# A change to a kernel

A Trainium2 kernel in Tile for eight cores. Each change is traced through the code before it is run; then its result is given, and at the end why.

## The inputs

From the reference program:

~~~python
kernel_name = 'mk_seq_preln_d1_jaxref_r8_30e4da'
_drawn_inputs = setup_float32
def setup_float32(seed: int=0):
    np.random.seed(seed)
    _w = jnp.asarray
    def _L0_attn_setup():
        import math
        import jax, jax.numpy as jnp
        import numpy as np
        N_EMBD = 128
        N_HEAD = 16
        HEAD_DIM = N_EMBD // N_HEAD
        key = jax.random.key(0)
        k1, k2, k3, k4, k5 = jax.random.split(key, 5)
        B, T, C = (1, 512, N_EMBD)
        s = 1.0 / math.sqrt(C)
        return {'x': jax.random.normal(k1, (B, T, C), dtype=jnp.float32), 'w_qkv': jax.random.normal(k2, (C, 3 * C), dtype=jnp.float32) * s, 'b_qkv': jnp.zeros((3 * C,), dtype=jnp.float32), 'w_proj': jax.random.normal(k3, (C, C), dtype=jnp.float32) * s, 'b_proj': jnp.zeros((C,), dtype=jnp.float32)}
    _L0_attn_in = _L0_attn_setup()
    def _L0_ffn_setup():
        import jax, jax.numpy as jnp
        import numpy as np
        B, S, D, H, E = (4, 256, 128, 512, 8)
        THRESHOLD = 0.5
        key = jax.random.key(0)
        ks = jax.random.split(key, 7)
        s_in = 1.0 / np.sqrt(D)
        s_h = 1.0 / np.sqrt(H)
        return {'x': jax.random.normal(ks[0], (B, S, D), dtype=jnp.float32), 'Wg': jax.random.uniform(ks[1], (D, E), jnp.float32, -s_in, s_in), 'bg': jax.random.uniform(ks[2], (E,), jnp.float32, -s_in, s_in), 'W1': jax.random.uniform(ks[3], (E, D, H), jnp.float32, -s_in, s_in), 'b1': jax.random.uniform(ks[4], (E, H), jnp.float32, -s_in, s_in), 'W2': jax.random.uniform(ks[5], (E, H, D), jnp.float32, -s_h, s_h), 'b2': jax.random.uniform(ks[6], (E, D), jnp.float32, -s_h, s_h)}
    _L0_ffn_in = _L0_ffn_setup()
    _d = {'L0_attn_x': _L0_attn_in['x'], 'L0_attn_w_qkv': _L0_attn_in['w_qkv'], 'L0_attn_b_qkv': _L0_attn_in['b_qkv'], 'L0_attn_w_proj': _L0_attn_in['w_proj'], 'L0_attn_b_proj': _L0_attn_in['b_proj'], 'L0_ffn_Wg': _L0_ffn_in['Wg'], 'L0_ffn_bg': _L0_ffn_in['bg'], 'L0_ffn_W1': _L0_ffn_in['W1'], 'L0_ffn_b1': _L0_ffn_in['b1'], 'L0_ffn_W2': _L0_ffn_in['W2'], 'L0_ffn_b2': _L0_ffn_in['b2']}
    _x0 = _d['L0_attn_x']
    _d['L0_attn_x'] = jax.random.normal(jax.random.fold_in(jax.random.key(0), 1), (8, 512, 128), dtype=_x0.dtype)
    del _x0
    return _d
def setup_float32(seed=0):
    import zlib
    import numpy as np
    out = dict(_drawn_inputs(seed))
    spreads = {'L0_attn_b_qkv': (0.0, 0.1), 'L0_attn_b_proj': (0.0, 0.1)}
    factors = {}
    for name, (base, spread) in spreads.items():
        noise = np.random.default_rng([zlib.crc32(name.encode()), seed]).standard_normal(out[name].shape)
        drawn = base * np.exp(spread * noise) if base else spread * noise
        out[name] = jnp.asarray(drawn.astype(out[name].dtype))
    for name, factor in factors.items():
        out[name] = (out[name] * factor).astype(out[name].dtype)
    return out
def setup_inputs():
    return {k: jnp.asarray(v).astype(jnp.bfloat16) for k, v in setup_float32(0).items()}
~~~

## The kernel

This version passes the check below.

~~~python
import concourse.bass as bass
import concourse.tile as tile
from concourse import mybir
FP32 = mybir.dt.float32
BF16 = mybir.dt.bfloat16
ALU = mybir.AluOpType
ACT = mybir.ActivationFunctionType
GROUPS = [list(range(8))]
EPS = 1e-5
SCALE = 8.0 ** -0.5
def input_shard_spec():
    return {"L0_attn_x": (("core_a", "core_b", "hbm"), None, None)}
def kernel(tc, ins, outs):
    nc = tc.nc
    out = outs[0][:, :, :]
    x_in = ins["L0_attn_x"][0, :, :]
    w_qkv = ins["L0_attn_w_qkv"]
    b_qkv = ins["L0_attn_b_qkv"][:]
    w_proj = ins["L0_attn_w_proj"]
    b_proj = ins["L0_attn_b_proj"][:]
    Wg, bg = ins["L0_ffn_Wg"][:, :], ins["L0_ffn_bg"][:]
    W1, b1 = ins["L0_ffn_W1"][:, :, :], ins["L0_ffn_b1"][:, :]
    W2, b2 = ins["L0_ffn_W2"][:, :, :], ins["L0_ffn_b2"][:, :]
    with (
        tc.sbuf_pool(name="const", bufs=1) as cp,
        tc.sbuf_pool(name="work", bufs=2) as wp,
        tc.psum_pool(name="ps", bufs=1) as pp,
    ):
        xs = cp.tile([128, 4, 128], BF16, name="xs")
        xv = x_in.rearrange("(b p) c -> p b c", p=128)
        nc.sync.dma_start(out=xs[:, 0:1], in_=xv[:, 0:1])
        nc.sync.dma_start(out=xs[:, 1:4], in_=xv[:, 1:4])
        wr = cp.tile([128, 384], BF16, name="wr")
        rb = cp.tile([128, 384], BF16, name="rb")
        nc.gpsimd.memset(rb[0:1], 0.0)
        nc.scalar.dma_start(out=wr[1:128], in_=w_qkv[1:128, :])
        nc.scalar.dma_start(out=rb[1:128], in_=w_qkv[0:1, :].to_broadcast([127, 384]))
        nc.scalar.dma_start(out=wr[0:1], in_=b_qkv.unsqueeze(0))
        bpb = cp.tile([128, 128], BF16, name="bpb")
        nc.sync.dma_start(out=bpb[:], in_=b_proj.unsqueeze(0).to_broadcast([128, 128]))
        wproj = cp.tile([128, 128], BF16, name="wproj")
        nc.sync.dma_start(out=wproj[:], in_=w_proj[:, :])
        wgr = cp.tile([128, 8], BF16, name="wgr")
        rbg = cp.tile([128, 8], BF16, name="rbg")
        nc.gpsimd.memset(rbg[0:1], 0.0)
        nc.sync.dma_start(out=wgr[1:128], in_=Wg[1:128, :])
        nc.sync.dma_start(out=rbg[1:128], in_=Wg[0:1, :].to_broadcast([127, 8]))
        nc.sync.dma_start(out=wgr[0:1], in_=bg.unsqueeze(0))
        w1r = cp.tile([128, 8, 512], BF16, name="w1r")
        rb1 = cp.tile([128, 8, 512], BF16, name="rb1")
        nc.gpsimd.memset(rb1[0:1], 0.0)
        W1v = W1.rearrange("e d h -> d e h")
        nc.sync.dma_start(out=w1r[1:128], in_=W1v[1:128])
        nc.sync.dma_start(out=rb1[1:128], in_=W1v[0:1].to_broadcast([127, 8, 512]))
        nc.sync.dma_start(out=w1r[0:1], in_=b1.unsqueeze(0))
        w2 = cp.tile([128, 8, 4, 128], BF16, name="w2")
        nc.sync.dma_start(out=w2[:], in_=W2.rearrange("e (p c) d -> p e c d", c=4))
        b2p = cp.tile([128, 1024], BF16, name="b2p")
        nc.gpsimd.memset(b2p[:], 0.0)
        nc.sync.dma_start(out=b2p[0:1], in_=b2.rearrange("e d -> (e d)").unsqueeze(0))
        ident = cp.tile([128, 128], BF16, name="ident")
        nc.gpsimd.memset(ident[:], 0.0)
        nc.gpsimd.affine_select(out=ident[:], in_=ident[:], compare_op=ALU.not_equal, fill=1.0,
                                base=0, pattern=[[-1, 128]], channel_multiplier=1)
        e0 = cp.tile([128, 128], BF16, name="e0")
        nc.gpsimd.memset(e0[:], 0.0)
        nc.gpsimd.memset(e0[0:1], 1.0)
        mhalf = cp.tile([128, 4], FP32, name="mhalf")
        nc.gpsimd.memset(mhalf[:], -0.5)
        dummy = cp.tile([128, 1], FP32, name="dummy")
        nc.scalar.activation(out=dummy[:], in_=mhalf[:, 0:1], func=ACT.Exp)
        wq = cp.tile([128, 4, 4, 32], BF16, name="wq")
        wk = cp.tile([128, 4, 4, 32], BF16, name="wk")
        wv = cp.tile([128, 16, 9], BF16, name="wv")
        nc.gpsimd.memset(wq[:], 0.0)
        nc.gpsimd.memset(wk[:], 0.0)
        nc.gpsimd.memset(wv[:], 0.0)
        def wview(t, lo):
            return t[:, lo:lo + 128].rearrange("p (g i d) -> p g i d", g=4, i=4)
        nc.vector.tensor_tensor(out=wq[:, :, :, 0:8], in0=wview(wr, 0), in1=wview(rb, 0), op=ALU.subtract)
        nc.vector.tensor_tensor(out=wk[:, :, :, 0:8], in0=wview(wr, 128), in1=wview(rb, 128), op=ALU.subtract)
        vv = lambda t: t[:, 256:384].rearrange("p (h d) -> p h d", d=8)
        nc.vector.tensor_tensor(out=wv[:, :, 0:8], in0=vv(wr), in1=vv(rb), op=ALU.subtract)
        nc.vector.memset(wv[0:1, :, 8:9], 1.0)
        wg = cp.tile([128, 8], BF16, name="wg")
        nc.gpsimd.tensor_tensor(out=wg[:], in0=wgr[:], in1=rbg[:], op=ALU.subtract)
        w1 = cp.tile([128, 8, 4, 128], BF16, name="w1")
        for e in range(8):
            nc.gpsimd.tensor_tensor(out=w1[:, e].rearrange("p c j -> p j c"), in0=w1r[:, e].rearrange("p (j c) -> p j c", c=4),
                                    in1=rb1[:, e].rearrange("p (j c) -> p j c", c=4), op=ALU.subtract)
        xn = cp.tile([128, 4, 128], BF16, name="xn")
        nc.gpsimd.memset(xn[:, :, 0:1], 1.0)
        xb = cp.tile([128, 4, 128], FP32, name="xb")
        xnT = cp.tile([128, 4, 128], BF16, name="xnT")
        qT = cp.tile([128, 4, 4, 128], BF16, name="qT")
        kT = cp.tile([128, 4, 4, 128], BF16, name="kT")
        V = cp.tile([128, 4, 16, 9], BF16, name="V")
        def layernorm(src, dst, tag):
            st = wp.tile([128, 6], FP32, name="st", tag="st" + tag)
            mv = wp.tile([128, 2], FP32, name="mv", tag="mv" + tag)
            rs = wp.tile([128, 1], FP32, name="rs", tag="rs" + tag)
            nc.vector.bn_stats(out=st[:], in_=src)
            nc.vector.bn_aggr(out=mv[:], in_=st[:])
            nc.gpsimd.tensor_scalar(out=rs[:], in0=mv[:, 1:2], scalar1=EPS, scalar2=None, op0=ALU.add)
            nc.gpsimd.tensor_tensor(out=rs[:], in0=rs[:], in1=mhalf[:, 0:1], op=ALU.pow)
            nc.vector.tensor_scalar(out=dst, in0=src[:, 1:128], scalar1=mv[:, 0:1], scalar2=rs[:],
                                    op0=ALU.subtract, op1=ALU.mult)
        for b in range(4):
            layernorm(xs[:, b], xn[:, b, 1:128], "1")
            pt = pp.tile([128, 128], BF16, name="pt", tag="m")
            nc.tensor.transpose(pt[:], xn[:, b], ident[:])
            nc.scalar.copy(out=xnT[:, b], in_=pt[:])
            pq = pp.tile([128, 512], FP32, name="pq", tag="h", bufs=2)
            for g in range(4):
                nc.tensor.matmul(pq[:, g * 128:(g + 1) * 128], wq[:, g].rearrange("p i r -> p (i r)"), xnT[:, b], start=True, stop=True)
            nc.vector.tensor_copy(out=qT[:, b], in_=pq[:].rearrange("p (g t) -> p g t", g=4))
            pk = pp.tile([128, 512], FP32, name="pk", tag="h", bufs=2)
            for g in range(4):
                nc.tensor.matmul(pk[:, g * 128:(g + 1) * 128], wk[:, g].rearrange("p i r -> p (i r)"), xnT[:, b], start=True, stop=True)
            nc.scalar.copy(out=kT[:, b], in_=pk[:].rearrange("p (g t) -> p g t", g=4))
            pv = pp.tile([128, 144], FP32, name="pv", tag="m")
            nc.tensor.matmul(pv[:], xnT[:, b], wv[:].rearrange("p h d -> p (h d)"), start=True, stop=True)
            nc.vector.tensor_copy(out=V[:, b].rearrange("p h d -> p (h d)"), in_=pv[:])
        nc.gpsimd.tensor_tensor(out=xb[:], in0=xs[:], in1=bpb[:].unsqueeze(1).to_broadcast([128, 4, 128]), op=ALU.add)
        mine = cp.tile([128, 4, 128], BF16, name="mine")
        x1s = cp.tile([128, 4, 128], FP32, name="x1s")
        xn2 = cp.tile([128, 4, 128], BF16, name="xn2")
        nc.gpsimd.memset(xn2[:, :, 0:1], 1.0)
        def attention(qb):
            po = pp.tile([128, 16, 9], FP32, name="po", tag="o")
            for n, kb in enumerate(range(qb, -1, -1)):
                P = wp.tile([128, 4, 4, 128], BF16, name="P", tag="P", bufs=3)
                for i in range(4):
                    S = pp.tile([128, 4, 128], FP32, name="S", tag="S", bufs=3)
                    for g in range(4):
                        nc.tensor.matmul(S[:, g], kT[32 * i:32 * i + 32, kb, g], qT[32 * i:32 * i + 32, qb, g],
                                         start=True, stop=True)
                    nc.scalar.activation(out=P[:, i], in_=S[:], func=ACT.Exp, scale=SCALE)
                    if kb == qb:
                        nc.gpsimd.affine_select(out=P[:, i], in_=P[:, i], compare_op=ALU.is_ge, fill=0.0, base=0,
                                                pattern=[[0, 4], [1, 128]], channel_multiplier=-1)
                for i in range(4):
                    for g in range(4):
                        h = 4 * g + i
                        nc.tensor.matmul(po[:, h], P[:, i, g], V[:, kb, h], start=(n == 0 and i == 0 and g == 0),
                                         stop=(n == qb), skip_group_check=True)
            rec = wp.tile([128, 16, 1], FP32, name="rec")
            nc.vector.reciprocal(rec[:], po[:, :, 8:9])
            at = wp.tile([128, 16, 8], BF16, name="at")
            nc.vector.tensor_tensor(out=at[:], in0=po[:, :, 0:8], in1=rec[:].to_broadcast([128, 16, 8]), op=ALU.mult)
            return at
        def ffn(qb, at, act_experts):
            pt = pp.tile([128, 128], BF16, name="pt", tag="m")
            nc.tensor.transpose(pt[:], at[:].rearrange("p h d -> p (h d)"), ident[:])
            aT = wp.tile([128, 128], BF16, name="aT")
            nc.vector.tensor_copy(out=aT[:], in_=pt[:])
            pj = pp.tile([128, 128], FP32, name="pj", tag="m")
            nc.tensor.matmul(pj[:], aT[:], wproj[:], start=True, stop=True)
            nc.vector.tensor_tensor(out=x1s[:, qb], in0=pj[:], in1=xb[:, qb], op=ALU.add)
            layernorm(x1s[:, qb], xn2[:, qb, 1:128], "2")
            pt2 = pp.tile([128, 128], BF16, name="pt2", tag="m")
            nc.tensor.transpose(pt2[:], xn2[:, qb], ident[:])
            xT = wp.tile([128, 128], BF16, name="xT")
            nc.vector.tensor_copy(out=xT[:], in_=pt2[:])
            pg = pp.tile([128, 8], FP32, name="pg", tag="m")
            nc.tensor.matmul(pg[:], xT[:], wg[:], start=True, stop=True)
            th = wp.tile([128, 8], FP32, name="th")
            nc.scalar.activation(out=th[:], in_=pg[:], func=ACT.Tanh, scale=0.5)
            pr = wp.tile([128, 8], FP32, name="pr")
            nc.vector.tensor_scalar(out=pr[:], in0=th[:], scalar1=0.5, scalar2=0.5, op0=ALU.mult, op1=ALU.add)
            wt = wp.tile([128, 8], FP32, name="wt")
            nc.vector.scalar_tensor_tensor(out=wt[:], in0=pr[:], scalar=0.5, in1=pr[:], op0=ALU.is_gt, op1=ALU.mult)
            acc = wp.tile([128, 128], FP32, name="acc")
            for half in range(2):
                y = pp.tile([128, 4, 128], FP32, name="y", tag="y")
                nc.tensor.matmul(y[:].rearrange("p e d -> p (e d)"), e0[:], b2p[:, half * 512:(half + 1) * 512],
                                 start=True, stop=False, skip_group_check=True)
                for j in range(4):
                    e = half * 4 + j
                    hp = pp.tile([128, 4, 128], FP32, name="hp", tag="h", bufs=2)
                    for c in range(4):
                        nc.tensor.matmul(hp[:, c], w1[:, e, c], xT[:], start=True, stop=True)
                    hT = wp.tile([128, 4, 128], BF16, name="hT", bufs=3)
                    if e in act_experts:
                        nc.scalar.activation(out=hT[:], in_=hp[:], func=ACT.Relu)
                    else:
                        nc.vector.tensor_scalar_max(hT[:], hp[:], 0.0)
                    for c in range(4):
                        nc.tensor.matmul(y[:, j], hT[:, c], w2[:, e, c], start=False, stop=(c == 3), skip_group_check=True)
                for j in range(4):
                    e = half * 4 + j
                    last = e == 7
                    nc.vector.scalar_tensor_tensor(out=mine[:, qb] if last else acc[:], in0=y[:, j], scalar=wt[:, e:e + 1],
                                                   in1=x1s[:, qb] if e == 0 else acc[:], op0=ALU.mult, op1=ALU.add)
        ats = {}
        for qb in range(4):
            ats[qb] = attention(qb)
            if qb > 0:
                ffn(qb - 1, ats[qb - 1], (1, 4, 6))
        ffn(3, ats[3], (1, 3, 5, 7))
        every = cp.tile([128, 8, 512], BF16, name="every")
        with tc.collective(replica_groups=GROUPS, shared_outs=[every[:]], sems=1) as cc:
            (recv,) = cc.sems
            inc = cc.remote_dma_broadcast_einops(every[:], mine[:].rearrange("p b c -> p (b c)"), remote_sem=recv,
                                                 repeat="R p f -> S p R f")
            cc.wait_inc(recv, inc, acquire=[every[:]])
        ov = out.rearrange("r (b p) c -> p r b c", p=128)
        for r in range(8):
            nc.sync.dma_start(out=ov[:, r], in_=every[:, r].rearrange("p (b c) -> p b c", b=4))
~~~

## The check

Each version is built for the chip and then run in the instruction-level simulator with its race detector on. The run must end, and the outputs must be finite and agree with the reference within bounds. A version can fail by a data race, a semaphore race, a deadlock, NaN or inf, wrong values, a read of memory that it has not written, or a refusal by the build. The simulator fills memory that was never written with NaN and refuses most reads of bytes that still belong to an earlier tile. Tile gives a tile its slot at its first write; tiles of one tag take their slots in the order in which the code first writes them, while other ready work may be reordered; a deadlock over slots is found when the kernel is built. The race detector takes semaphore waits and drains, with what follows from them, as order. Queue order serves between TensorE's matmuls and transposes, except in the row-tile case below; on another engine it does not order a compute instruction's write after an earlier compute instruction's read, whatever the distance. It also counts as data races, when nothing orders them, two engines on one PSUM bank and 32-partition quadrant, reads included; two matmuls from different row tiles of one tiling mode into one bank and quadrant; and two Pool instructions in which different Q7 cores both read or both write the same 16 partitions, the cores being counted from each operand's start partition. A wait on an engine's compute instruction covers its earlier compute instructions. Most reads of SBUF or PSUM bytes last written under another tensor's name are refused, padding included.

## Change 1, to the kernel above

~~~diff
--- before.py
+++ after.py
@@ -3,8 +3,10 @@
 from concourse import mybir
 FP32 = mybir.dt.float32
 BF16 = mybir.dt.bfloat16
+U32 = mybir.dt.uint32
 ALU = mybir.AluOpType
 ACT = mybir.ActivationFunctionType
+ENG = mybir.EngineType
 GROUPS = [list(range(8))]
 EPS = 1e-5
 SCALE = 8.0 ** -0.5
@@ -23,181 +25,353 @@
     W2, b2 = ins["L0_ffn_W2"][:, :, :], ins["L0_ffn_b2"][:, :]
     with (
         tc.sbuf_pool(name="const", bufs=1) as cp,
-        tc.sbuf_pool(name="work", bufs=2) as wp,
         tc.psum_pool(name="ps", bufs=1) as pp,
+        tc.manual_schedule(engines={ENG.PE, ENG.Activation, ENG.DVE, ENG.Pool, ENG.SP}),
     ):
+        V_, G_, A_, P_ = nc.vector, nc.gpsimd, nc.scalar, nc.tensor
         xs = cp.tile([128, 4, 128], BF16, name="xs")
-        xv = x_in.rearrange("(b p) c -> p b c", p=128)
-        nc.sync.dma_start(out=xs[:, 0:1], in_=xv[:, 0:1])
-        nc.sync.dma_start(out=xs[:, 1:4], in_=xv[:, 1:4])
         wr = cp.tile([128, 384], BF16, name="wr")
         rb = cp.tile([128, 384], BF16, name="rb")
-        nc.gpsimd.memset(rb[0:1], 0.0)
-        nc.scalar.dma_start(out=wr[1:128], in_=w_qkv[1:128, :])
-        nc.scalar.dma_start(out=rb[1:128], in_=w_qkv[0:1, :].to_broadcast([127, 384]))
-        nc.scalar.dma_start(out=wr[0:1], in_=b_qkv.unsqueeze(0))
         bpb = cp.tile([128, 128], BF16, name="bpb")
-        nc.sync.dma_start(out=bpb[:], in_=b_proj.unsqueeze(0).to_broadcast([128, 128]))
         wproj = cp.tile([128, 128], BF16, name="wproj")
-        nc.sync.dma_start(out=wproj[:], in_=w_proj[:, :])
-        wgr = cp.tile([128, 8], BF16, name="wgr")
-        rbg = cp.tile([128, 8], BF16, name="rbg")
-        nc.gpsimd.memset(rbg[0:1], 0.0)
-        nc.sync.dma_start(out=wgr[1:128], in_=Wg[1:128, :])
-        nc.sync.dma_start(out=rbg[1:128], in_=Wg[0:1, :].to_broadcast([127, 8]))
-        nc.sync.dma_start(out=wgr[0:1], in_=bg.unsqueeze(0))
+        wg = cp.tile([128, 8], BF16, name="wg")
+        wg0 = cp.tile([128, 8], BF16, name="wg0")
         w1r = cp.tile([128, 8, 512], BF16, name="w1r")
         rb1 = cp.tile([128, 8, 512], BF16, name="rb1")
-        nc.gpsimd.memset(rb1[0:1], 0.0)
-        W1v = W1.rearrange("e d h -> d e h")
-        nc.sync.dma_start(out=w1r[1:128], in_=W1v[1:128])
-        nc.sync.dma_start(out=rb1[1:128], in_=W1v[0:1].to_broadcast([127, 8, 512]))
-        nc.sync.dma_start(out=w1r[0:1], in_=b1.unsqueeze(0))
         w2 = cp.tile([128, 8, 4, 128], BF16, name="w2")
-        nc.sync.dma_start(out=w2[:], in_=W2.rearrange("e (p c) d -> p e c d", c=4))
-        b2p = cp.tile([128, 1024], BF16, name="b2p")
-        nc.gpsimd.memset(b2p[:], 0.0)
-        nc.sync.dma_start(out=b2p[0:1], in_=b2.rearrange("e d -> (e d)").unsqueeze(0))
+        b2s = cp.tile([8, 128], BF16, name="b2s")
+        zt = cp.tile([8, 512], BF16, name="zt")
+        mhalf = cp.tile([128, 4], FP32, name="mhalf")
+        dummy = cp.tile([128, 1], FP32, name="dummy")
         ident = cp.tile([128, 128], BF16, name="ident")
-        nc.gpsimd.memset(ident[:], 0.0)
-        nc.gpsimd.affine_select(out=ident[:], in_=ident[:], compare_op=ALU.not_equal, fill=1.0,
-                                base=0, pattern=[[-1, 128]], channel_multiplier=1)
-        e0 = cp.tile([128, 128], BF16, name="e0")
-        nc.gpsimd.memset(e0[:], 0.0)
-        nc.gpsimd.memset(e0[0:1], 1.0)
-        mhalf = cp.tile([128, 4], FP32, name="mhalf")
-        nc.gpsimd.memset(mhalf[:], -0.5)
-        dummy = cp.tile([128, 1], FP32, name="dummy")
-        nc.scalar.activation(out=dummy[:], in_=mhalf[:, 0:1], func=ACT.Exp)
         wq = cp.tile([128, 4, 4, 32], BF16, name="wq")
         wk = cp.tile([128, 4, 4, 32], BF16, name="wk")
         wv = cp.tile([128, 16, 9], BF16, name="wv")
-        nc.gpsimd.memset(wq[:], 0.0)
-        nc.gpsimd.memset(wk[:], 0.0)
-        nc.gpsimd.memset(wv[:], 0.0)
+        w1 = cp.tile([128, 8, 512], BF16, name="w1")
+        xn = cp.tile([128, 4, 128], BF16, name="xn")
+        xb = cp.tile([128, 4, 128], FP32, name="xb")
+        xnT = [cp.tile([128, 128], BF16, name=f"xnT{b}") for b in range(4)]
+        qT = [cp.tile([128, 4, 128], BF16, name=f"qT{b}") for b in range(4)]
+        kT = [cp.tile([128, 4, 128], BF16, name=f"kT{b}") for b in range(4)]
+        V = [cp.tile([128, 16, 9], BF16, name=f"V{b}") for b in range(4)]
+        PT = {(qb, kb): cp.tile([128, 4, 4, 128], BF16, name=f"P{qb}{kb}") for qb in range(4) for kb in range(qb + 1)}
+        at = [cp.tile([128, 16, 8], BF16, name=f"at{b}") for b in range(4)]
+        x1s = [cp.tile([128, 128], FP32, name=f"x1s{b}") for b in range(4)]
+        xn2 = [cp.tile([128, 128], BF16, name=f"xn2{b}") for b in range(4)]
+        xT = [cp.tile([128, 128], BF16, name=f"xT{b}") for b in range(4)]
+        wt = [cp.tile([128, 8], BF16, name=f"wt{b}") for b in range(4)]
+        wT = [cp.tile([8, 128], BF16, name=f"wT{b}") for b in range(4)]
+        wB = [cp.tile([128, 8, 128], BF16, name=f"wB{b}") for b in range(4)]
+        mine = cp.tile([128, 4, 128], BF16, name="mine")
+        xv = x_in.rearrange("(b p) c -> p b c", p=128)
+        W1v = W1.rearrange("e d h -> d e h")
+        W2v = W2.rearrange("e (p c) d -> p e c d", c=4)
+        sy = nc.sync
+        sy.dma_start(out=xs[:, 0:1], in_=xv[:, 0:1])
+        A_.dma_start(out=wr[1:128], in_=w_qkv[1:128, :])
+        sy.dma_start(out=rb[1:128], in_=w_qkv[0:1, :].to_broadcast([127, 384]))
+        A_.dma_start(out=wr[0:1], in_=b_qkv.unsqueeze(0))
+        sy.dma_start(out=xs[:, 1:4], in_=xv[:, 1:4])
+        sy.dma_start(out=bpb[:], in_=b_proj.unsqueeze(0).to_broadcast([128, 128]))
+        sy.dma_start(out=wproj[:], in_=w_proj[:, :])
+        sy.dma_start(out=w1r[0:1], in_=b1.unsqueeze(0))
+        sy.dma_start(out=w1r[1:128, 0:4], in_=W1v[1:128, 0:4])
+        sy.dma_start(out=rb1[1:128, 0:4], in_=W1v[0:1, 0:4].to_broadcast([127, 4, 512]))
+        sy.dma_start(out=wg[1:128], in_=Wg[1:128, :])
+        sy.dma_start(out=wg[0:1], in_=bg.unsqueeze(0))
+        sy.dma_start(out=wg0[:], in_=Wg[0:1, :].to_broadcast([128, 8]))
+        V_.memset(zt[:].bitcast(U32), 0)
+        sy.dma_start(out=rb1[0:1], in_=zt[:])
+        sy.dma_start(out=w2[:, 0:4], in_=W2v[:, 0:4])
+        sy.dma_start(out=w1r[1:128, 4:8], in_=W1v[1:128, 4:8])
+        sy.dma_start(out=rb1[1:128, 4:8], in_=W1v[0:1, 4:8].to_broadcast([127, 4, 512]))
+        sy.dma_start(out=b2s[:], in_=b2[:, :])
+        sy.dma_start(out=w2[:, 4:8], in_=W2v[:, 4:8])
+        V_.memset(wq[:].bitcast(U32), 0)
+        V_.memset(wk[:].bitcast(U32), 0)
+        V_.memset(wv[:], 0.0)
+        V_.memset(wv[0:1, :, 8:9], 1.0)
+        V_.memset(rb[0:1].bitcast(U32), 0)
+        G_.memset(mhalf[:], -0.5)
+        A_.activation(out=dummy[:], in_=mhalf[:, 0:1], func=ACT.Exp)
+        G_.memset(ident[:], 0.0)
+        G_.affine_select(out=ident[:], in_=ident[:], compare_op=ALU.not_equal, fill=1.0,
+                         base=0, pattern=[[-1, 128]], channel_multiplier=1)
+        G_.memset(xn[:, :, 0:1], 1.0)
+        class Sched:
+            LAT = {"PE": {"PE": 0.0, "ACT": 0.19, "DVE": 0.19, "Pool": 0.2},
+                   "ACT": {"PE": 0.17, "ACT": 0.13, "DVE": 0.16, "Pool": 0.18},
+                   "DVE": {"PE": 0.17, "ACT": 0.17, "DVE": 0.13, "Pool": 0.17},
+                   "Pool": {"PE": 0.17, "ACT": 0.17, "DVE": 0.1, "Pool": 0.1}}
+            def __init__(self):
+                self.ops = {}
+                self.banks = {"S": 1, "h": 2, "y": 1, "m": 1}
+            def add(self, name, eng, dur, deps, fn, take=None, give=None, at=0.0, prio=0.0, mode=0):
+                assert name not in self.ops, name
+                self.ops[name] = dict(name=name, eng=eng, dur=dur, deps=deps, fn=fn, take=take, give=give, at=at, prio=prio, mode=mode)
+            def run(self, free):
+                ops = self.ops
+                rank = {}
+                users = {n: [] for n in ops}
+                for n, o in ops.items():
+                    for d in o["deps"]:
+                        users[d].append(n)
+                def height(n):
+                    if n not in rank:
+                        o = ops[n]
+                        rank[n] = o["dur"] + max([self.LAT[o["eng"]][ops[u]["eng"]] + height(u) for u in users[n]], default=0.0)
+                    return rank[n]
+                for n in ops:
+                    height(n)
+                end, order, left = {}, [], dict(ops)
+                slots = {t: [0.0] * k for t, k in self.banks.items()}
+                held = {}
+                mode = 0
+                while left:
+                    best = None
+                    for n, o in left.items():
+                        if any(d not in end for d in o["deps"]):
+                            continue
+                        if o["take"] and not slots[o["take"][0]]:
+                            continue
+                        t = max([free[o["eng"]], o["at"]] + [end[d] + self.LAT[ops[d]["eng"]][o["eng"]] for d in o["deps"]])
+                        if o["take"]:
+                            t = max(t, min(slots[o["take"][0]]))
+                        if o["eng"] == "PE" and o["mode"] != mode:
+                            t += 0.1
+                        key = (round(t, 3), -(rank[n] + o["prio"]), n)
+                        if best is None or key < best[0]:
+                            best = (key, n, t)
+                    assert best, ("stuck", list(left))
+                    _, n, t = best
+                    o = left.pop(n)
+                    e = t + o["dur"]
+                    end[n] = e
+                    free[o["eng"]] = e
+                    if o["eng"] == "PE":
+                        mode = o["mode"]
+                    if o["take"]:
+                        tag, key = o["take"]
+                        slots[tag].remove(min(slots[tag]))
+                        held[tag, key] = True
+                    if o["give"]:
+                        held.pop(o["give"])
+                        slots[o["give"][0]].append(e + 0.17)
+                    order.append((t, n))
+                self.order, self.end = order, end
+                return [ops[n]["fn"] for _, n in sorted(order, key=lambda z: z[0])]
+        s = Sched()
+        add = s.add
+        T = {}
+        def tile_ps(key, shape, dt, tag, bufs=1):
+            T[key] = pp.tile(shape, dt, name=key[0], tag=tag, bufs=bufs)
+            return T[key]
+        def tile_sb(key, shape, dt):
+            T[key] = cp.tile(shape, dt, name="_".join(map(str, key)))
+            return T[key]
+        COL = 0.066
+        COLD = 0.107
+        st = cp.tile([128, 4, 6], FP32, name="st")
+        mv = cp.tile([128, 4, 2], FP32, name="mv")
+        rs1 = cp.tile([128, 4], FP32, name="rs1")
         def wview(t, lo):
             return t[:, lo:lo + 128].rearrange("p (g i d) -> p g i d", g=4, i=4)
-        nc.vector.tensor_tensor(out=wq[:, :, :, 0:8], in0=wview(wr, 0), in1=wview(rb, 0), op=ALU.subtract)
-        nc.vector.tensor_tensor(out=wk[:, :, :, 0:8], in0=wview(wr, 128), in1=wview(rb, 128), op=ALU.subtract)
-        vv = lambda t: t[:, 256:384].rearrange("p (h d) -> p h d", d=8)
-        nc.vector.tensor_tensor(out=wv[:, :, 0:8], in0=vv(wr), in1=vv(rb), op=ALU.subtract)
-        nc.vector.memset(wv[0:1, :, 8:9], 1.0)
-        wg = cp.tile([128, 8], BF16, name="wg")
-        nc.gpsimd.tensor_tensor(out=wg[:], in0=wgr[:], in1=rbg[:], op=ALU.subtract)
-        w1 = cp.tile([128, 8, 4, 128], BF16, name="w1")
+        def vview(t):
+            return t[:, 256:384].rearrange("p (h d) -> p h d", d=8)
+        WARR, X0, X1 = 3.6, 2.2, 4.0
+        add("wq", "DVE", 0.135, [], lambda: V_.tensor_tensor(out=wq[:, :, :, 0:8], in0=wview(wr, 0), in1=wview(rb, 0), op=ALU.subtract), at=WARR, prio=50)
+        add("wk", "DVE", 0.135, [], lambda: V_.tensor_tensor(out=wk[:, :, :, 0:8], in0=wview(wr, 128), in1=wview(rb, 128), op=ALU.subtract), at=WARR, prio=49)
+        add("wv", "DVE", 0.135, [], lambda: V_.tensor_tensor(out=wv[:, :, 0:8], in0=vview(wr), in1=vview(rb), op=ALU.subtract), at=WARR)
+        add("xb", "Pool", 1.1, [], lambda: G_.tensor_tensor(out=xb[:], in0=xs[:], in1=bpb[:].unsqueeze(1).to_broadcast([128, 4, 128]), op=ALU.add), at=8.0)
+        def rstd(rs, var):
+            G_.tensor_scalar(out=rs, in0=var, scalar1=EPS, scalar2=None, op0=ALU.add)
+            G_.tensor_tensor(out=rs, in0=rs, in1=mhalf[:, 0:rs.shape[-1]], op=ALU.pow)
+        def ln1(bs, at):
+            def stats(b):
+                return lambda: V_.bn_stats(out=st[:, b], in_=xs[:, b])
+            def aggr(b):
+                return lambda: V_.bn_aggr(out=mv[:, b], in_=st[:, b])
+            for b in bs:
+                add(f"bn{b}", "DVE", 0.2, [], stats(b), at=at)
+                add(f"ag{b}", "DVE", 0.075, [f"bn{b}"], aggr(b))
+            lo, hi = bs[0], bs[-1] + 1
+            add(f"rs{lo}", "Pool", 0.8, [f"ag{b}" for b in bs],
+                lambda: rstd(rs1[:, lo:hi], mv[:, lo:hi, 1:2].rearrange("p b o -> p (b o)")))
+        ln1([0], X0)
+        ln1([1, 2, 3], X1)
+        def qkv(b):
+            c = 0.107
+            src = f"rs{min(b, 1)}"
+            add(f"nm{b}", "DVE", 0.22, [src], lambda: V_.tensor_scalar(
+                out=xn[:, b, 1:128], in0=xs[:, b, 1:128], scalar1=mv[:, b, 0:1], scalar2=rs1[:, b:b + 1], op0=ALU.subtract, op1=ALU.mult))
+            add(f"t{b}", "PE", c, [f"nm{b}"], lambda: P_.transpose(tile_ps(("pt", b), [128, 128], BF16, "m")[:], xn[:, b], ident[:]), take=("m", f"t{b}"))
+            if b == 0:
+                add(f"xt{b}", "ACT", 0.158, [f"t{b}"], lambda: A_.copy(out=xnT[b][:], in_=T["pt", b][:]), give=("m", f"t{b}"))
+            else:
+                add(f"xt{b}", "DVE", 0.131, [f"t{b}"], lambda: V_.tensor_copy(out=xnT[b][:], in_=T["pt", b][:]), give=("m", f"t{b}"))
+            def mm(w, key):
+                def go():
+                    p = tile_ps((key, b), [128, 4, 128], FP32, "h", 2)
+                    for g in range(4):
+                        P_.matmul(p[:, g], w[:, g].rearrange("p i r -> p (i r)"), xnT[b][:], start=True, stop=True)
+                return go
+            add(f"q{b}", "PE", 4 * c, [f"xt{b}", "wq"], mm(wq, "pq"), take=("h", f"q{b}"))
+            add(f"k{b}", "PE", 4 * c, [f"xt{b}", "wk"], mm(wk, "pk"), take=("h", f"k{b}"))
+            add(f"qe{b}", "DVE", 0.6, [f"q{b}"], lambda: V_.tensor_copy(out=qT[b][:], in_=T["pq", b][:]), give=("h", f"q{b}"))
+            if b in (0, 3):
+                add(f"ke{b}", "ACT", 0.48, [f"k{b}"], lambda: A_.copy(out=kT[b][:], in_=T["pk", b][:]), give=("h", f"k{b}"))
+            else:
+                add(f"ke{b}", "DVE", 0.6, [f"k{b}"], lambda: V_.tensor_copy(out=kT[b][:], in_=T["pk", b][:]), give=("h", f"k{b}"))
+            add(f"v{b}", "PE", 0.12, [f"xt{b}", "wv"], lambda: P_.matmul(
+                tile_ps(("pv", b), [128, 144], FP32, "y")[:], xnT[b][:], wv[:].rearrange("p h d -> p (h d)"), start=True, stop=True), take=("y", f"v{b}"))
+            add(f"ve{b}", "DVE", 0.215, [f"v{b}"], lambda: V_.tensor_copy(
+                out=V[b][:].rearrange("p h d -> p (h d)"), in_=T["pv", b][:]), give=("y", f"v{b}"))
+        for b in range(4):
+            qkv(b)
+        def attn(qb, kb):
+            u = f"{qb}{kb}"
+            P = PT[qb, kb]
+            def mm():
+                S = tile_ps(("S", qb, kb), [128, 4, 4, 128], FP32, "S")
+                for g in range(4):
+                    for i in range(4):
+                        P_.matmul(S[:, i, g], kT[kb][32 * i:32 * i + 32, g], qT[qb][32 * i:32 * i + 32, g], start=True, stop=True)
+            def ex(i):
+                return lambda: A_.activation(out=P[:, i:i + 2], in_=T["S", qb, kb][:, i:i + 2], func=ACT.Exp, scale=SCALE)
+            def mask(i):
+                return lambda: G_.affine_select(out=P[:, i:i + 2], in_=P[:, i:i + 2], compare_op=ALU.is_ge, fill=0.0, base=0,
+                                                pattern=[[0, 8], [1, 128]], channel_multiplier=-1)
+            prev = f"{qb}{kb + 1}" if kb < qb else (f"{qb - 1}0" if qb else None)
+            add("s" + u, "PE", 0.35, [f"qe{qb}", f"ke{kb}"] + (["eb" + prev] if prev else []), mm, take=("S", u), mode=1)
+            add("ea" + u, "ACT", 0.904, ["s" + u], ex(0))
+            add("eb" + u, "ACT", 0.904, ["s" + u, "ea" + u], ex(2), give=("S", u))
+            if kb == qb:
+                add("ma" + u, "Pool", 1.033, ["ea" + u], mask(0))
+                add("mb" + u, "Pool", 1.033, ["eb" + u], mask(2))
+        def pvs(qb):
+            kbs = list(range(qb, -1, -1))
+            parts = [kbs] if qb == 0 else [kbs[:-1], kbs[-1:]]
+            def go(part, first, last):
+                def f():
+                    po = tile_ps(("po", qb), [128, 16, 9], FP32, "m") if first else T["po", qb]
+                    for n, kb in enumerate(part):
+                        for i in range(4):
+                            for g in range(4):
+                                h = 4 * g + i
+                                P_.matmul(po[:, h], PT[qb, kb][:, i, g], V[kb][:, h], start=(first and n == 0 and i == 0 and g == 0),
+                                          stop=(last and kb == 0), skip_group_check=True)
+                return f
+            for k, part in enumerate(parts):
+                deps = [f"ve{kb}" for kb in part] + [f"eb{qb}{kb}" for kb in part]
+                if qb in part:
+                    deps += [f"ma{qb}{qb}", f"mb{qb}{qb}"]
+                if k == 0 and qb:
+                    deps.append(f"wbe{qb - 1}1")
+                if k == 1:
+                    deps.append(f"pv{qb}0")
+                add(f"pv{qb}{k}", "PE", 0.43 * len(part), deps, go(part, k == 0, k == len(parts) - 1),
+                    take=("m", f"o{qb}") if k == 0 else None)
+            add(f"rec{qb}", "DVE", 0.165, [f"pv{qb}{len(parts) - 1}"], lambda: V_.reciprocal(
+                tile_sb(("rec", qb), [128, 16, 1], FP32)[:], T["po", qb][:, :, 8:9]))
+            add(f"at{qb}", "DVE", 0.2, [f"rec{qb}"], lambda: V_.tensor_tensor(
+                out=at[qb][:], in0=T["po", qb][:, :, 0:8], in1=T["rec", qb][:].to_broadcast([128, 16, 8]), op=ALU.mult), give=("m", f"o{qb}"))
+        def prologue(qb):
+            add(f"ta{qb}", "PE", COL, [f"at{qb}"], lambda: P_.transpose(
+                tile_ps(("pa", qb), [128, 128], BF16, "m")[:], at[qb][:].rearrange("p h d -> p (h d)"), ident[:]), take=("m", f"ta{qb}"))
+            add(f"ate{qb}", "DVE", 0.131, [f"ta{qb}"], lambda: V_.tensor_copy(
+                out=tile_sb(("aT", qb), [128, 128], BF16)[:], in_=T["pa", qb][:]), give=("m", f"ta{qb}"))
+            add(f"pj{qb}", "PE", COL, [f"ate{qb}"], lambda: P_.matmul(
+                tile_ps(("pj", qb), [128, 128], FP32, "m")[:], T["aT", qb][:], wproj[:], start=True, stop=True), take=("m", f"pj{qb}"))
+            add(f"x1{qb}", "DVE", 0.2, [f"pj{qb}", "xb"], lambda: V_.tensor_tensor(
+                out=x1s[qb][:], in0=T["pj", qb][:], in1=xb[:, qb], op=ALU.add), give=("m", f"pj{qb}"))
+            add(f"bs{qb}", "DVE", 0.2, [f"x1{qb}"], lambda: V_.bn_stats(out=tile_sb(("st2", qb), [128, 6], FP32)[:], in_=x1s[qb][:]))
+            add(f"ba{qb}", "DVE", 0.075, [f"bs{qb}"], lambda: V_.bn_aggr(out=tile_sb(("mv2", qb), [128, 2], FP32)[:], in_=T["st2", qb][:]))
+            add(f"rs2{qb}", "Pool", 0.78, [f"ba{qb}"], lambda: rstd(tile_sb(("rs2", qb), [128, 1], FP32)[:], T["mv2", qb][:, 1:2]), prio=20)
+            add(f"c0{qb}", "Pool", 0.34, [f"rs2{qb}"], lambda: G_.tensor_scalar(
+                out=tile_sb(("c0", qb), [128, 1], FP32)[:], in0=x1s[qb][:, 0:1], scalar1=T["mv2", qb][:, 0:1], scalar2=T["rs2", qb][:],
+                op0=ALU.subtract, op1=ALU.mult))
+            add(f"n2{qb}", "DVE", 0.256, [f"rs2{qb}"], lambda: V_.tensor_scalar(
+                out=xn2[qb][:, 1:128], in0=x1s[qb][:, 1:128], scalar1=T["mv2", qb][:, 0:1], scalar2=T["rs2", qb][:], op0=ALU.subtract, op1=ALU.mult))
+            add(f"tb{qb}", "PE", COL, [f"n2{qb}"], lambda: P_.transpose(
+                tile_ps(("px", qb), [128, 128], BF16, "m")[:], xn2[qb][:], ident[:]), take=("m", f"tb{qb}"))
+            add(f"xT{qb}", "DVE", 0.131, [f"tb{qb}"], lambda: V_.tensor_copy(out=xT[qb][:], in_=T["px", qb][:]), give=("m", f"tb{qb}"))
+            add(f"pg{qb}", "PE", 0.02, [f"xT{qb}"], lambda: P_.matmul(
+                tile_ps(("pg", qb), [128, 8], FP32, "m")[:], xT[qb][:], wg[:], start=True, stop=True), take=("m", f"pg{qb}"))
+            add(f"z{qb}", "DVE", 0.138, [f"pg{qb}", f"c0{qb}"], lambda: V_.scalar_tensor_tensor(
+                out=tile_sb(("z", qb), [128, 8], FP32)[:], in0=wg0[:], scalar=T["c0", qb][:], in1=T["pg", qb][:], op0=ALU.mult, op1=ALU.add),
+                give=("m", f"pg{qb}"))
+            add(f"th{qb}", "ACT", 0.1, [f"z{qb}"], lambda: A_.activation(
+                out=tile_sb(("th", qb), [128, 8], FP32)[:], in_=T["z", qb][:], func=ACT.Tanh, scale=0.5), prio=20)
+            add(f"pr{qb}", "DVE", 0.07, [f"th{qb}"], lambda: V_.tensor_scalar(
+                out=tile_sb(("pr", qb), [128, 8], FP32)[:], in0=T["th", qb][:], scalar1=0.5, scalar2=0.5, op0=ALU.mult, op1=ALU.add))
+            add(f"wt{qb}", "DVE", 0.08, [f"pr{qb}"], lambda: V_.scalar_tensor_tensor(
+                out=wt[qb][:], in0=T["pr", qb][:], scalar=0.5, in1=T["pr", qb][:], op0=ALU.is_gt, op1=ALU.mult))
+            for half in range(2):
+                def bc(half=half):
+                    p = tile_ps(("pw", qb, half), [128, 4, 128], FP32, "m")
+                    for j in range(4):
+                        e = 4 * half + j
+                        P_.matmul(p[:, j], wt[qb][:, e:e + 1].to_broadcast([128, 128]), ident[:], start=True, stop=True)
+                add(f"wb{qb}{half}", "PE", 4 * COL, [f"wt{qb}"], bc, take=("m", f"wb{qb}{half}"))
+                eng = "ACT" if half == 0 else "DVE"
+                def ev(half=half, eng=eng):
+                    o = wB[qb][:, 4 * half:4 * half + 4]
+                    if eng == "ACT":
+                        A_.copy(out=o, in_=T["pw", qb, half][:])
+                    else:
+                        V_.tensor_copy(out=o, in_=T["pw", qb, half][:])
+                add(f"wbe{qb}{half}", eng, 0.48 if eng == "ACT" else 0.6, [f"wb{qb}{half}"], ev, give=("m", f"wb{qb}{half}"), prio=10)
+            add(f"tw{qb}", "PE", COL, [f"wt{qb}"], lambda: P_.transpose(
+                tile_ps(("pwt", qb), [8, 128], BF16, "m")[:], wt[qb][:], ident[:]), take=("m", f"tw{qb}"))
+            add(f"wT{qb}", "DVE", 0.131, [f"tw{qb}"], lambda: V_.tensor_copy(out=wT[qb][:], in_=T["pwt", qb][:]), give=("m", f"tw{qb}"))
+        def prep_w1(e, eng, at):
+            E = {"DVE": V_, "Pool": G_}[eng]
+            add(f"w1{e}", eng, 0.335 if eng == "DVE" else 1.1, [], lambda: E.tensor_tensor(
+                out=w1[:, e], in0=w1r[:, e], in1=rb1[:, e], op=ALU.subtract), at=at, prio=-100 if eng == "Pool" else -3)
         for e in range(8):
-            nc.gpsimd.tensor_tensor(out=w1[:, e].rearrange("p c j -> p j c"), in0=w1r[:, e].rearrange("p (j c) -> p j c", c=4),
-                                    in1=rb1[:, e].rearrange("p (j c) -> p j c", c=4), op=ALU.subtract)
-        xn = cp.tile([128, 4, 128], BF16, name="xn")
-        nc.gpsimd.memset(xn[:, :, 0:1], 1.0)
-        xb = cp.tile([128, 4, 128], FP32, name="xb")
-        xnT = cp.tile([128, 4, 128], BF16, name="xnT")
-        qT = cp.tile([128, 4, 4, 128], BF16, name="qT")
-        kT = cp.tile([128, 4, 4, 128], BF16, name="kT")
-        V = cp.tile([128, 4, 16, 9], BF16, name="V")
-        def layernorm(src, dst, tag):
-            st = wp.tile([128, 6], FP32, name="st", tag="st" + tag)
-            mv = wp.tile([128, 2], FP32, name="mv", tag="mv" + tag)
-            rs = wp.tile([128, 1], FP32, name="rs", tag="rs" + tag)
-            nc.vector.bn_stats(out=st[:], in_=src)
-            nc.vector.bn_aggr(out=mv[:], in_=st[:])
-            nc.gpsimd.tensor_scalar(out=rs[:], in0=mv[:, 1:2], scalar1=EPS, scalar2=None, op0=ALU.add)
-            nc.gpsimd.tensor_tensor(out=rs[:], in0=rs[:], in1=mhalf[:, 0:1], op=ALU.pow)
-            nc.vector.tensor_scalar(out=dst, in0=src[:, 1:128], scalar1=mv[:, 0:1], scalar2=rs[:],
-                                    op0=ALU.subtract, op1=ALU.mult)
+            prep_w1(e, "Pool" if e % 2 else "DVE", 9.0 if e < 4 else 13.5)
+        def ffn(qb):
+            on_act = ON_ACT[qb]
+            add(f"yi{qb}", "PE", COL, [f"wT{qb}"], lambda: P_.matmul(
+                tile_ps(("y", qb), [128, 128], FP32, "y")[:], wT[qb][:], b2s[:], start=True, stop=False, skip_group_check=True), take=("y", f"y{qb}"))
+            for e in range(8):
+                u = f"{qb}{e}"
+                half = e // 4
+                act = e in on_act
+                if act:
+                    add("xw" + u, "Pool", 0.38, [f"xT{qb}", f"wbe{qb}{half}"], lambda e=e: G_.tensor_tensor(
+                        out=tile_sb(("xw", qb, e), [128, 128], BF16)[:], in0=xT[qb][:], in1=wB[qb][:, e], op=ALU.mult))
+                def h(e=e, act=act):
+                    hp = tile_ps(("hp", qb, e), [128, 4, 128], FP32, "h", 2)
+                    src = T["xw", qb, e] if act else xT[qb]
+                    for c in range(4):
+                        P_.matmul(hp[:, c], w1[:, e].rearrange("p (j c) -> p c j", c=4)[:, c], src[:], start=True, stop=True)
+                add("h" + u, "PE", 4 * COL, ["xw" + u if act else f"xT{qb}", f"w1{e}"], h, take=("h", u))
+                def r(e=e, act=act):
+                    hT = tile_sb(("hT", qb, e), [128, 4, 128], BF16)
+                    if act:
+                        A_.activation(out=hT[:], in_=T["hp", qb, e][:], func=ACT.Relu)
+                    else:
+                        V_.scalar_tensor_tensor(out=hT[:], in0=T["hp", qb, e][:], scalar=0.0,
+                                                in1=wB[qb][:, e:e + 1].to_broadcast([128, 4, 128]), op0=ALU.max, op1=ALU.mult)
+                add("r" + u, "ACT" if act else "DVE", 0.48 if act else 0.6, ["h" + u] + ([] if act else [f"wbe{qb}{half}"]), r, give=("h", u))
+                def y(e=e):
+                    for c in range(4):
+                        P_.matmul(T["y", qb][:], T["hT", qb, e][:, c], w2[:, e, c], start=False, stop=(e == 7 and c == 3), skip_group_check=True)
+                add("y" + u, "PE", 4 * COL, ["r" + u] + ([f"y{qb}{e - 1}"] if e else [f"yi{qb}"]), y)
+            add(f"out{qb}", "DVE", 0.2, [f"y{qb}7"], lambda: V_.tensor_tensor(
+                out=mine[:, qb], in0=T["y", qb][:], in1=x1s[qb][:], op=ALU.add), give=("y", f"y{qb}"))
+        ON_ACT = [(3, 6), (0, 3, 6), (0, 2, 4, 6), (0, 2, 4, 6)]
+        for qb in range(4):
+            for kb in range(qb, -1, -1):
+                attn(qb, kb)
+            pvs(qb)
+            prologue(qb)
+            ffn(qb)
         for b in range(4):
-            layernorm(xs[:, b], xn[:, b, 1:128], "1")
-            pt = pp.tile([128, 128], BF16, name="pt", tag="m")
-            nc.tensor.transpose(pt[:], xn[:, b], ident[:])
-            nc.scalar.copy(out=xnT[:, b], in_=pt[:])
-            pq = pp.tile([128, 512], FP32, name="pq", tag="h", bufs=2)
-            for g in range(4):
-                nc.tensor.matmul(pq[:, g * 128:(g + 1) * 128], wq[:, g].rearrange("p i r -> p (i r)"), xnT[:, b], start=True, stop=True)
-            nc.vector.tensor_copy(out=qT[:, b], in_=pq[:].rearrange("p (g t) -> p g t", g=4))
-            pk = pp.tile([128, 512], FP32, name="pk", tag="h", bufs=2)
-            for g in range(4):
-                nc.tensor.matmul(pk[:, g * 128:(g + 1) * 128], wk[:, g].rearrange("p i r -> p (i r)"), xnT[:, b], start=True, stop=True)
-            nc.scalar.copy(out=kT[:, b], in_=pk[:].rearrange("p (g t) -> p g t", g=4))
-            pv = pp.tile([128, 144], FP32, name="pv", tag="m")
-            nc.tensor.matmul(pv[:], xnT[:, b], wv[:].rearrange("p h d -> p (h d)"), start=True, stop=True)
-            nc.vector.tensor_copy(out=V[:, b].rearrange("p h d -> p (h d)"), in_=pv[:])
-        nc.gpsimd.tensor_tensor(out=xb[:], in0=xs[:], in1=bpb[:].unsqueeze(1).to_broadcast([128, 4, 128]), op=ALU.add)
-        mine = cp.tile([128, 4, 128], BF16, name="mine")
-        x1s = cp.tile([128, 4, 128], FP32, name="x1s")
-        xn2 = cp.tile([128, 4, 128], BF16, name="xn2")
-        nc.gpsimd.memset(xn2[:, :, 0:1], 1.0)
-        def attention(qb):
-            po = pp.tile([128, 16, 9], FP32, name="po", tag="o")
-            for n, kb in enumerate(range(qb, -1, -1)):
-                P = wp.tile([128, 4, 4, 128], BF16, name="P", tag="P", bufs=3)
-                for i in range(4):
-                    S = pp.tile([128, 4, 128], FP32, name="S", tag="S", bufs=3)
-                    for g in range(4):
-                        nc.tensor.matmul(S[:, g], kT[32 * i:32 * i + 32, kb, g], qT[32 * i:32 * i + 32, qb, g],
-                                         start=True, stop=True)
-                    nc.scalar.activation(out=P[:, i], in_=S[:], func=ACT.Exp, scale=SCALE)
-                    if kb == qb:
-                        nc.gpsimd.affine_select(out=P[:, i], in_=P[:, i], compare_op=ALU.is_ge, fill=0.0, base=0,
-                                                pattern=[[0, 4], [1, 128]], channel_multiplier=-1)
-                for i in range(4):
-                    for g in range(4):
-                        h = 4 * g + i
-                        nc.tensor.matmul(po[:, h], P[:, i, g], V[:, kb, h], start=(n == 0 and i == 0 and g == 0),
-                                         stop=(n == qb), skip_group_check=True)
-            rec = wp.tile([128, 16, 1], FP32, name="rec")
-            nc.vector.reciprocal(rec[:], po[:, :, 8:9])
-            at = wp.tile([128, 16, 8], BF16, name="at")
-            nc.vector.tensor_tensor(out=at[:], in0=po[:, :, 0:8], in1=rec[:].to_broadcast([128, 16, 8]), op=ALU.mult)
-            return at
-        def ffn(qb, at, act_experts):
-            pt = pp.tile([128, 128], BF16, name="pt", tag="m")
-            nc.tensor.transpose(pt[:], at[:].rearrange("p h d -> p (h d)"), ident[:])
-            aT = wp.tile([128, 128], BF16, name="aT")
-            nc.vector.tensor_copy(out=aT[:], in_=pt[:])
-            pj = pp.tile([128, 128], FP32, name="pj", tag="m")
-            nc.tensor.matmul(pj[:], aT[:], wproj[:], start=True, stop=True)
-            nc.vector.tensor_tensor(out=x1s[:, qb], in0=pj[:], in1=xb[:, qb], op=ALU.add)
-            layernorm(x1s[:, qb], xn2[:, qb, 1:128], "2")
-            pt2 = pp.tile([128, 128], BF16, name="pt2", tag="m")
-            nc.tensor.transpose(pt2[:], xn2[:, qb], ident[:])
-            xT = wp.tile([128, 128], BF16, name="xT")
-            nc.vector.tensor_copy(out=xT[:], in_=pt2[:])
-            pg = pp.tile([128, 8], FP32, name="pg", tag="m")
-            nc.tensor.matmul(pg[:], xT[:], wg[:], start=True, stop=True)
-            th = wp.tile([128, 8], FP32, name="th")
-            nc.scalar.activation(out=th[:], in_=pg[:], func=ACT.Tanh, scale=0.5)
-            pr = wp.tile([128, 8], FP32, name="pr")
-            nc.vector.tensor_scalar(out=pr[:], in0=th[:], scalar1=0.5, scalar2=0.5, op0=ALU.mult, op1=ALU.add)
-            wt = wp.tile([128, 8], FP32, name="wt")
-            nc.vector.scalar_tensor_tensor(out=wt[:], in0=pr[:], scalar=0.5, in1=pr[:], op0=ALU.is_gt, op1=ALU.mult)
-            acc = wp.tile([128, 128], FP32, name="acc")
-            for half in range(2):
-                y = pp.tile([128, 4, 128], FP32, name="y", tag="y")
-                nc.tensor.matmul(y[:].rearrange("p e d -> p (e d)"), e0[:], b2p[:, half * 512:(half + 1) * 512],
-                                 start=True, stop=False, skip_group_check=True)
-                for j in range(4):
-                    e = half * 4 + j
-                    hp = pp.tile([128, 4, 128], FP32, name="hp", tag="h", bufs=2)
-                    for c in range(4):
-                        nc.tensor.matmul(hp[:, c], w1[:, e, c], xT[:], start=True, stop=True)
-                    hT = wp.tile([128, 4, 128], BF16, name="hT", bufs=3)
-                    if e in act_experts:
-                        nc.scalar.activation(out=hT[:], in_=hp[:], func=ACT.Relu)
-                    else:
-                        nc.vector.tensor_scalar_max(hT[:], hp[:], 0.0)
-                    for c in range(4):
-                        nc.tensor.matmul(y[:, j], hT[:, c], w2[:, e, c], start=False, stop=(c == 3), skip_group_check=True)
-                for j in range(4):
-                    e = half * 4 + j
-                    last = e == 7
-                    nc.vector.scalar_tensor_tensor(out=mine[:, qb] if last else acc[:], in0=y[:, j], scalar=wt[:, e:e + 1],
-                                                   in1=x1s[:, qb] if e == 0 else acc[:], op0=ALU.mult, op1=ALU.add)
-        ats = {}
-        for qb in range(4):
-            ats[qb] = attention(qb)
-            if qb > 0:
-                ffn(qb - 1, ats[qb - 1], (1, 4, 6))
-        ffn(3, ats[3], (1, 3, 5, 7))
+            G_.memset(xn2[b][:, 0:1], 1.0)
+        for fn in s.run({"PE": 0.0, "ACT": 3.6, "DVE": 2.0, "Pool": 2.6}):
+            fn()
         every = cp.tile([128, 8, 512], BF16, name="every")
         with tc.collective(replica_groups=GROUPS, shared_outs=[every[:]], sems=1) as cc:
             (recv,) = cc.sems
~~~

### Trace

1. The hunks in order.
   - Adds `U32`, `ENG`; replaces pool `wp` with `tc.manual_schedule` over five engines.
   - Gives every SBUF tile its own name in `cp`: ten `PT` tiles, and per-block `qT`, `kT`, `V`, `x1s`, `wB`.
   - Reorders and splits the loads of `w1r`, `rb1`, `w2`; zeroes `rb1[0:1]` by DMA from `zt`.
   - Gate: raw `wg`, plus `wg0` and `c0` in place of a subtraction.
   - Adds `Sched`, which orders closures; PSUM tags become S (4 banks, bufs 1), h (2), y (1), m (1).
   - FFN: gate weights folded into `hT` or `xw`; one accumulator `y` [128,128]; `b2` enters through `wT`, K=8.
   - The collective and the stores stay.

2. PSUM space. `S` is [128,4,4,128] FP32, 8192 bytes, four banks. The others fit one bank: `pw` 2048 bytes, `po` 576, `pv` 576. 4+2+1+1 = 8 banks of 8.

3. SBUF. drop Roughly 150 KiB against about 208 usable, so space is not close.

4. Do row tiles share a bank in the scores? `P_.matmul(S[:, i, g], kT[kb][32 * i:32 * i + 32, g], ...)` puts row tile i at byte 2048·i, bank i. At g=0, i=0..3 write banks 0,1,2,3; g=3 repeats them at the last quarter. The Trainium skill's PSUM page says different row tiles may not access one bank at once; here each keeps its own bank, also across successive `S` tiles. Closed by the `i`-major layout.

5. Is S rewritten under a reader? `ea` reads banks 0–1, `eb` banks 2–3, and the next `s` lists `eb`+prev, with Tile's slot release behind it. `eb` follows `ea` on ACT, and a wait on it covers the earlier one. No overlap.

6. `yi`: `wT[qb]` [8,128] and `b2s` [8,128], K=8, a small row tile into bank y; the following `y` matmuls use K=128, another tiling mode. The same-mode row-tile conflict does not arise. `start=True` covers all 128 columns, later matmuls use `start=False`, and only the `y` tag touches this bank until `out`. The sum holds `b2` and eight experts.

7. `po`: `start` only at first, n=0, i=0, g=0, clearing the bank; other heads find clear bits and overwrite, then accumulate. For qb=3 the parts are [3,2,1] and [0]; the second reuses `T["po", qb]` with first=False. Matmuls between the parts cannot take m, because it is given back only by `at{qb}`.

8. Does slot order deadlock? A taker's t is at least the giver's end + 0.17, and the closures are sorted by t, so each tile's last reader is emitted before the next tile's first write of that slot. For m: `pv10` holds it until `at1`; `at1` needs `eb10`, hence `s10`, `qe1`, `ke0`, none of which take m, and `qe1` is already done. For h: `h00` and `h01` may hold both slots until `wbe`, which needs m; no m holder needs h. For qb=3, `pv30` waits for `wbe21` first. `r` never waits on `y`, so the ordered y chain cannot block h.

9. The h tag has two slots and readers may end out of order: an ACT `r` can free its slot before an earlier DVE `r`. With a free pool the third tile takes the freed slot. A strict rotation would make PE wait for a reader emitted later; Tile takes slots from a free pool, so the question closes on that.

10. Do closures bind the right values? `h`, `r`, `y`, `bc`, `ev` take defaults; `qkv`, `attn`, `prologue` take parameters; `go` binds `part`. `lo`, `hi` are local to one `ln1` call. Op names are distinct ("rs0", "rs1", "rs20", "h00", "hp" only as a tile), so the assert does not fire.

11. Written before read. `rb[0:1]` memset, `rb[1:128]` DMA; `rb1` row 0 from `zt`, rows 1–127 in two halves; `w1r` likewise; `wg` row 0 from `bg`, others from `Wg`; `xn` column 0 memset, columns 1–127 by `nm`; `xn2` column 0 memset just before `s.run`. `hT`, `xw`, `z`, `aT` are produced by listed deps. Nothing is read unwritten.

12. Arithmetic. z = Σ_{d≥1} xn·Wg + bg + Wg0·c0, equal to the former subtraction form. `wb`: the broadcast column times `ident` gives wt[n,e] on every partition. DVE: max(h,0)·w; ACT: relu(W1·(w·x)) = w·relu, since w ≥ 0 and row 0 of `xT` carries 1, scaling the bias too. `w1` is now stored (j c), and the stride-4 view picks h = 4j+c, matching `w2`. Residual `x1s` is added in `out`. The values agree.

13. Engine rules. Pool operands (`x1s`, `mv2`, `xT`, `wB`, `P`) are all SBUF and start at partition 0, so cores keep their own partitions. Each DVE instruction has at most one PSUM tensor: `z`, `r`, `at`, `out`. The stationary step 0 in `wb` lies inside the skill's TensorE fast-weight-load range of -1,023 to 1,024. `tw` is bf16 in and out, [8,128].

14. Shape checks of the builder. `rb1[0:1]` is [1,8,512] against `zt[:]` [8,512]: 4096 elements in the same order, ranks unequal. `affine_select` on [128,2,4,128] has pattern [[0,8],[1,128]]: 1024 elements, ranks unequal. `mv[:, lo:hi, 1:2].rearrange("p b o -> p (b o)")` merges a size-1 dim. Each moves the right elements; the Trainium skill does not say whether ranks must match, so no refusal follows from the printed lines.

15. Collective: `mine` is complete after the four `out` ops; broadcast, wait and stores come later in program order on all engines, with the acquire unchanged.

16. Weighed: no race, cycle or wrong value follows. The riskiest new access is the row-tiled write of `S`, closed by bank i per row tile i. What remains is a builder refusal over unequal ranks. The forecast is that the version passes.

Verdict before the run: it passes the check (chance of passing: 70 in 100).

### Result

The version passed the check.

## Why change 1 passed

A near version deadlocked:

~~~text
concourse.bass_interp.DeadlockException: Deadlock detected!
Tile xw_943 (needed by I-944, InstTensorTensor from kernel.py::343) is waiting for a slot of tag 'xw' (without tag= or offset=, a tile's tag is its name) of pool 'work' (bufs=4); all of that tag's slots are held by xw_503, xw_708, xw_896, xw_898.
If the tiles on a line above must be live at the same time, raise bufs= for their tag or give some of them another tag.
Core 0, ins I-947, InstTensorScalarPtr from kernel.py::291 deadlocked waiting for instruction I-944, InstTensorTensor from kernel.py::343 to start in instruction I-947
[cut]
~~~

From that version to this one:

~~~diff
--- before.py
+++ after.py
@@ -26,5 +26,4 @@
     with (
         tc.sbuf_pool(name="const", bufs=1) as cp,
-        tc.sbuf_pool(name="work", bufs=2) as wp,
         tc.psum_pool(name="ps", bufs=1) as pp,
         tc.manual_schedule(engines={ENG.PE, ENG.Activation, ENG.DVE, ENG.Pool, ENG.SP}),
@@ -168,6 +167,6 @@
             T[key] = pp.tile(shape, dt, name=key[0], tag=tag, bufs=bufs)
             return T[key]
-        def tile_sb(key, shape, dt, bufs=4):
-            T[key] = wp.tile(shape, dt, name=key[0], tag=key[0], bufs=bufs)
+        def tile_sb(key, shape, dt):
+            T[key] = cp.tile(shape, dt, name="_".join(map(str, key)))
             return T[key]
         COL = 0.066
@@ -350,5 +349,5 @@
                 add("h" + u, "PE", 4 * COL, ["xw" + u if act else f"xT{qb}", f"w1{e}"], h, take=("h", u))
                 def r(e=e, act=act):
-                    hT = tile_sb(("hT", qb, e), [128, 4, 128], BF16, bufs=6)
+                    hT = tile_sb(("hT", qb, e), [128, 4, 128], BF16)
                     if act:
                         A_.activation(out=hT[:], in_=T["hp", qb, e][:], func=ACT.Relu)
~~~

The weakest place is the scratch memory of an order fixed by hand. `Sched.run` models slots only for `self.banks = {"S": 1, "h": 2, "y": 1, "m": 1}`; SBUF scratch is not counted there. The closures are then emitted in that order under `tc.manual_schedule`, which leaves each listed engine's order alone, so on one engine nothing should move an instruction ahead of a write that waits for a slot.

What keeps it right is `T[key] = cp.tile(shape, dt, name="_".join(map(str, key)))`. Each key has its own name, hence its own tag and slot. The `ON_ACT` tuples give 2 + 3 + 4 + 4 = 13 `xw` tiles, and none waits for another's release.

The near version had `wp.tile(shape, dt, name=key[0], tag=key[0], bufs=bufs)` with `bufs=4`, so these 13 tiles shared four slots. Its message says that xw_943 waits for tag 'xw', whose four slots are held by xw_503, xw_708, xw_896 and xw_898, and that I-947 waits for I-944 to start. A slot comes free only after the `h` matmuls that read its tile. Likely the reader of at least one holder was placed behind the blocked Pool work; the message does not name that reader.

The deciding rule is in the message: tiles live at once need more `bufs` or other tags. Here each tile has its own tag.

On a chip. No chip run of this version is shown, and a pass in the simulator leaves that open.

The trace in hindsight. The forecast was right. Steps 8 and 9 close the PSUM slots, steps 4 and 5 the row-tiled `S`, and these reasons hold against the code. Step 15 is loose in its wording: `cc.wait_inc` places no wait on the engines; it declares the count, and later accesses to `every`, named in `acquire=`, here the reads by the stores, wait for it.

The trace only partly reached the main risk: step 1 notes that every SBUF tile has its own name, but no step asks whether SBUF scratch slots, absent from `banks`, could block the fixed order.

Step 14 left unequal ranks open, with no stated rule; the pass shows that the builder accepts those forms. Step 3's total is an estimate, far enough below the limit, and the build found space.

To carry over. When a kernel's instruction order is fixed by its own scheduler, check that every tag with fewer slots than tiles, SBUF scratch included, is modelled by that scheduler, or give each tile its own tag if space allows.
